# A change to a kernel

A Trainium2 kernel in raw Bass for eight cores. Each change is traced through the code before it is run; then its result is given, and at the end why.

## The inputs

From the reference program:

~~~python
kernel_name = 'mk_recurrent_d1_jaxref_1024_19e06c'
def setup_inputs(seed: int = 0):
    np.random.seed(seed)
    _w = jnp.asarray
    def _L0_attn_setup():
        import jax, jax.numpy as jnp
        import numpy as np
        EMBED_DIM = 1024
        NUM_HEADS = 16
        CONTEXT = 250
        MAX_PERIOD = 10000.0
        HEAD_DIM = EMBED_DIM // NUM_HEADS
        def _apply_rope(q, k):
            B, H, T, D = q.shape
            ds = jnp.arange(D // 2, dtype=jnp.float32)
            freqs = jnp.exp(ds * (-np.log(MAX_PERIOD) * 2.0 / D))
            ts = jnp.arange(T, dtype=jnp.float32)
            ang = ts[:, None] * freqs[None, :]
            cos = jnp.cos(ang)
            sin = jnp.sin(ang)
            def rot(x):
                xr = x.reshape(B, H, T, D // 2, 2)
                xa, xb = (xr[..., 0], xr[..., 1])
                ya = xa * cos - xb * sin
                yb = xa * sin + xb * cos
                return jnp.stack([ya, yb], axis=-1).reshape(B, H, T, D)
            return (rot(q), rot(k))
        key = jax.random.key(seed)
        k1, k2, k3 = jax.random.split(key, 3)
        B, T = (2, 2048)
        query = jax.random.normal(k1, (B, T, EMBED_DIM), jnp.float32)
        in_proj_w = jax.random.normal(k2, (3 * EMBED_DIM, EMBED_DIM), jnp.float32) * EMBED_DIM ** (-0.5)
        out_proj_w = jax.random.normal(k3, (EMBED_DIM, EMBED_DIM), jnp.float32) * EMBED_DIM ** (-0.5)
        return {'query': query, 'in_proj_w': in_proj_w, 'out_proj_w': out_proj_w}
    _L0_attn_in = _L0_attn_setup()
    def _L0_ffn_setup():
        import jax, jax.numpy as jnp
        import numpy as np
        import math
        D_IN = 1024
        FEATURES = (4096, 4096, 1024)
        BATCH, SEQ = (8, 2048)
        def _conn_dense(kernel_bool, x):
            w = jnp.where(kernel_bool, jnp.float32(1.0), jnp.float32(-1.0))
            return x @ w
        key = jax.random.key(seed)
        kx, kk0, kk1, kk2 = jax.random.split(key, 4)
        x = jax.random.normal(kx, (BATCH, SEQ, D_IN), dtype=jnp.float32)
        k0 = jax.random.randint(kk0, (2 * D_IN, FEATURES[0]), 0, 2).astype(jnp.bool_)
        k1 = jax.random.randint(kk1, (FEATURES[0], FEATURES[1]), 0, 2).astype(jnp.bool_)
        k2 = jax.random.randint(kk2, (FEATURES[1], FEATURES[2]), 0, 2).astype(jnp.bool_)
        s0 = jnp.asarray(1.0 / math.sqrt(2 * D_IN), dtype=jnp.float32)
        s1 = jnp.asarray(1.0 / math.sqrt(FEATURES[0]), dtype=jnp.float32)
        s2 = jnp.asarray(1.0 / math.sqrt(FEATURES[1]), dtype=jnp.float32)
        return {'x': x, 'k0': k0, 'k1': k1, 'k2': k2, 's0': s0, 's1': s1, 's2': s2}
    _L0_ffn_in = _L0_ffn_setup()
    _d = {
        "L0_attn_query": _L0_attn_in["query"],
        "L0_attn_in_proj_w": _L0_attn_in["in_proj_w"],
        "L0_attn_out_proj_w": _L0_attn_in["out_proj_w"],
        "L0_ffn_k0": _L0_ffn_in["k0"],
        "L0_ffn_k1": _L0_ffn_in["k1"],
        "L0_ffn_k2": _L0_ffn_in["k2"],
        "L0_ffn_s0": _L0_ffn_in["s0"],
        "L0_ffn_s1": _L0_ffn_in["s1"],
        "L0_ffn_s2": _L0_ffn_in["s2"],
    }
    _x0 = _d["L0_attn_query"]
    _d["L0_attn_query"] = jax.random.normal(jax.random.fold_in(jax.random.key(seed), 1), (8, 2048, 1024), dtype=_x0.dtype)
    del _x0
    return _d
~~~

## The kernel

This version passes the check below. Parts that the changes do not touch are left out, as marked.

~~~python
import numpy as np
import ml_dtypes
import concourse.bass as bass
import concourse.mybir as mybir
from concourse.bass_utils import run_bass_kernel_spmd
F32 = mybir.dt.float32
F16 = mybir.dt.float16
BF16 = mybir.dt.bfloat16
F8 = mybir.dt.float8e4
U8 = mybir.dt.uint8
U16 = mybir.dt.uint16
U32 = mybir.dt.uint32
AF = mybir.ActivationFunctionType
ALU = mybir.AluOpType
T_SEQ = 2048
DM = 1024
NB = 4
NEG_BIG = -1.0e30
H2_SCALE = 2.0 ** -10
F1_ORDER = [1, 6, 2, 7, 5, 4, 3]
FT_ORDER = [1, 2, 6, 7, 4, 5, 3]
FT_OUT = {2: "c11", 4: "c21", 5: "c22", 3: "c12"}
QUAD_OF = {"c11": "a11", "c21": "a21", "c22": "a22", "c12": "a12"}
F2_ORDERS = [[1, 2, 5, 6, 7, 4, 3]] + [[1, 5, 2, 6, 7, 4, 3]] * (NB - 2) + [[1, 5, 6, 7, 4, 3, 2]]
OUTPUTS = [["c11", "c22", "c21", "c12"]] * (NB - 1) + [["c22", "c21", "c12", "c11"]]
OUTPUT_OF = {2: "c11", 7: "c22", 4: "c21", 3: "c12"}
QUAD = dict(a11=0, a21=1, a12=2, a22=3, s2=4, s3=5, s4=6)
LEFT = {1: "a11", 2: "a12", 3: "s4", 4: "a22", 5: "a21", 6: "s2", 7: "s3"}
BANK = {1: 0, 2: 0, 6: 1, 7: 1, 4: 1, 5: 2, 3: 2}
RAW = {1: 0, 2: 2, 3: 3}
TSUM = {5: 0, 6: 1, 7: 2, 4: 3}
FIRST_F = 8
ROUNDS = ["f q f k f".split()] * 2 + ["f q f k f v".split()] * 4 + ["f q f v k f v".split(), "f q v f k f v".split()]
LN_SLOT = [4, 17, 30, 43]
WP_ORDER = [("qk", 0), ("qk", 1), ("v", 0), ("v", 1), ("qk", 2), ("qk", 3), ("qk", 4), ("qk", 5), ("qk", 6),
            ("v", 2), ("v", 3), ("qk", 7)]
WP_CASTS = {-1: 2, 0: 3, 1: 5, 2: 6, 3: 7, 4: 8, 5: 9, 6: 12, 7: 12}
KEPT0 = 8
WO_TILE = [0, 2, 3, 1]
OP_BEFORE = [{2: [0], 3: [1], 7: [2], 8: [3], 10: [4], 11: [5], 12: [6], 13: [7]}] * (NB - 1)
OP_BEFORE += [{2: [0], 3: [1], 8: [2], 9: [3], 10: [4], 11: [5], 12: [6], 13: [7]}]
def out_tile(b, n):
    th, fh = {"c11": (0, 0), "c22": (1, 1), "c21": (1, 0), "c12": (0, 1)}[OUTPUTS[b][n // 2]]
    return 2 * th + n % 2, fh
def build_nc():
    nc = bass.Bass("TRN2", target_bir_lowering=False, dynamic_dma_scratch_size=4096)
    dx = nc.dram_tensor("x", [T_SEQ, DM], F32, kind="ExternalInput")
    dwp = nc.dram_tensor("wp", [16, 128, 2048], F32, kind="ExternalInput")
    dk0a = nc.dram_tensor("k0a", [8, 128, 4096], U8, kind="ExternalInput")
    dk0b = nc.dram_tensor("k0b", [8, 128, 4096], U8, kind="ExternalInput")
    dk1 = nc.dram_tensor("k1", [8, 4, 128, 4096], U8, kind="ExternalInput")
    dk2 = nc.dram_tensor("k2", [4, 2, 128, 4096], U8, kind="ExternalInput")
    dmask = nc.dram_tensor("c_mask", [128, 384], F32, kind="ExternalInput")
    dsc = nc.dram_tensor("sc", [128, 3], F32, kind="ExternalInput")
    dident = nc.dram_tensor("c_ident", [128, 128], F16, kind="ExternalInput")
    dcos = nc.dram_tensor("c_cos", [128, T_SEQ], F32, kind="ExternalInput")
    dsin = nc.dram_tensor("c_sin", [128, T_SEQ], F32, kind="ExternalInput")
    dout = nc.dram_tensor("out", [T_SEQ, DM], F32, kind="ExternalOutput")
    dw0 = nc.dram_tensor("w0s", [8, 128, 4096], U8, kind="Internal")
    dw1 = nc.dram_tensor("w1s", [8, 4, 128, 4096], U8, kind="Internal")
    dw2 = nc.dram_tensor("w2s", [4, 2, 128, 4096], U8, kind="Internal")
    dwb = nc.dram_tensor("wps", [16, 128, 2048], BF16, kind="Internal")
    def sbuf(name, shape, dtype):
        return nc.alloc_sbuf_tensor(name, shape, dtype)
    def at(name, shape, dtype, base, off):
        return nc.alloc_sbuf_tensor_at(name, shape, dtype, offset=nc.lookup_mloc(base).addr + off)
    xn = sbuf("xn", [128, 8 * 512], F16)
    h1 = sbuf("h1", [128, 7 * 4096], F16)
    h2 = sbuf("h2", [128, 4 * 4096], F16)
# ... lines 70 to 77 left out
    xr = sbuf("xr", [128, 1024], F16)
# ... lines 79 to 81 left out
    s1h = [at(f"s1h_{i}", [128, 512], F16, s1[i], 0) for i in range(2)]
    s2h = [at(f"s2h_{i}", [128, 512], F16, s2[i], 0) for i in range(2)]
    s3h = [at(f"s3h_{i}", [128, 512], F16, s3[i], 0) for i in range(2)]
# ... lines 85 to 98 left out
    Pb = [at(f"P{i}", [128, 1536], F16, att, 6144 + i * 3072) for i in range(2)]
    PT = [at(f"PT{i}", [128, 3072], F16, att, 12288 + i * 6144) for i in range(2)]
# ... lines 101 to 106 left out
    ps = [nc.alloc_psum_tensor(f"ps{i}", [128, 512], F32) for i in range(8)]
    def sem(name):
        return nc.alloc_semaphore(name)
# ... lines 110 to 131 left out
    s_pt = [[sem(f"dma_probT{i}_{h}") for h in range(2)] for i in range(2)]
    s_xT = sem("dma_xT")
    s_hT = {q: [sem(f"dma_h2T_{q}_{c}") for c in range(2)] for q in ("c11", "c21", "c22", "c12")}
# ... lines 135 to 139 left out
    p_av = sem("pe_av")
# ... lines 141 to 144 left out
    a_c11 = sem("act_c11")
    a_r22 = sem("act_c22")
    a_r21 = sem("act_c21")
    a_r12 = sem("act_c12")
# ... lines 149 to 169 left out
    v_xn = sem("dve_ln_norm")
# ... lines 171 to 188 left out
    v_p = sem("dve_prob")
# ... lines 190 to 193 left out
    for i in range(16):
        swmask += [2 * i + 1, 2 * i]
    def wg(b, g):
        return 10 * b + g
    def wg2(b, c):
        return 10 * b + 8 + c
    def f1_done(b, g, m):
        return 7 * wg(b, g) + F1_ORDER.index(m) + 1
    def ft_done(b, G, m, c):
        return 70 * b + 14 * G + 2 * FT_ORDER.index(m) + c + 1
    def ft_unit(t):
        G, u = divmod(t, 14)
        return G, FT_ORDER[u // 2], u % 2
    def ft_bank(G, m, c):
        return 2 * ((G + (m in (6, 7, 4))) % 2) + c
    def av_bank(b, c):
        if b == 0:
            return 7
        G, u = divmod(6 * c + 9, 14)
        return ft_bank(G, 1 if 4 <= u < 10 else 6, 1)
    def hT_done(b, G, q, c):
        return s_hT[q][c], 16 * (4 * (b - 1) + G + 1)
    def score_bank(b, j, hh):
        return (4 if b else 3) + 2 * j + hh
    def f2_done(b, c, m):
        return 7 * wg2(b, 0) + 2 * F2_ORDERS[b].index(m) + c + 1
    ring = {}
    ring_loads = [0] * 8
    def ring_add(key, slot):
        ring_loads[slot] += 1
        ring[key] = (slot, ring_loads[slot])
# ... lines 225 to 237 left out
        for G in range(4):
# ... lines 239 to 246 left out
    def ring_wait(e, key):
        slot, count = ring[key]
        e.wait_ge(s_F[slot], 16 * count)
    def ring_tile(key):
        return ringF[ring[key][0]]
    conv_no = {}
    for b in range(1, NB):
        for G in range(4):
# ... lines 255 to 262 left out
    def wp_tile(kind, j):
        return j % 2 if kind == "qk" else 2 + j % 2
    def wp_row(kind, j):
        return {"qk": j, "v": 8 + j, "wo": 12 + j}[kind]
# ... lines 267 to 286 left out
    def cast_no(b, n):
        return 12 * b + n + 1
    def phase_a():
        f = v = 0
        for r in range(-1, 8):
            for kind in ROUNDS[r] if r >= 0 else ["f"] * FIRST_F:
                yield kind, r, f if kind == "f" else v if kind == "v" else r
                f += kind == "f"
                v += kind == "v"
    def x3_tile(g):
        return first[0] if g == 0 else ringP[g % 2]
    def x2_tile(g):
        return first[1] if g == 0 else ringP[2]
    def y_tile(g):
        return first[2] if g == 0 else ringP[3]
    def quad(h, name):
        return h[:, QUAD[name] * 4096:(QUAD[name] + 1) * 4096]
    def first_col(b, i):
        return max(0, 2 - i) * 128 if b == 0 else 0
    def silu_sem(b, n):
        return {"c11": a_c11, "c22": a_r22, "c21": a_r21, "c12": a_r12}[OUTPUTS[b][n // 2]], wg2(b, n % 2) + 1
    def pt_done(b, s):
        c, h = divmod(s, 2)
        return s_pt[c % 2][h], 16 * (4 * b + c // 2 + 1)
    def ring_key_free(key):
        kind = key[0]
# ... lines 313 to 341 left out
    with nc.Block() as block:
        @block.sync
        def _(e):
            held = {}
            def load(key, src):
                slot, _n = ring[key]
                for s, val in held.get(slot, []):
                    e.wait_ge(s, val)
                e.dma_start(ringF[slot][:], src).then_inc(s_F[slot], 16)
                held[slot] = ring_key_free(key)
            def load_seq(n):
                key = ring_seq[n]
                if key[0] == "d":
                    if key[1] == 1:
                        e.wait_ge(s_dst[key[2] % 4], 16 * 2)
                    load(key, dw0.ap()[key[2]])
                elif key[0] == "f1":
                    _k, b, g, m = key
                    if m in RAW:
                        load(key, dk1.ap()[g, RAW[m]])
                    else:
                        load(key, dw1.ap()[g, TSUM[m]])
                else:
                    _k, b, m, i = key
                    if m in RAW:
                        load(key, dk2.ap()[RAW[m], i])
                    else:
                        load(key, dw2.ap()[TSUM[m], i])
            def load_r(g, qi):
                load(("r", g, qi), dk1.ap()[g, qi])
            def prob_transpose(b, s):
                c, h = divmod(s, 2)
                e.wait_ge(v_p, 32 * b + 2 * s + 2)
                if 8 * b + c >= 2:
                    e.wait_ge(p_av, 8 * b + c - 1)
                dst = PT[c % 2][:, h * 1536:(h + 1) * 1536].rearrange("p (n t) -> p n t", n=12)
                e.dma_start_transpose(dst, Pb[s % 2][:]).then_inc(s_pt[c % 2][h], 16)
            def h2_transpose(b, t):
                G, m, c = ft_unit(t)
                if m not in FT_OUT:
                    return
                q = FT_OUT[m]
                w_no = wg(b, 2 * G + c)
                e.wait_ge({"c11": a_c11, "c21": a_r21, "c22": a_r22, "c12": a_r12}[q], w_no + 1)
                src = {"c11": s3h, "c21": s1h, "c22": s3h, "c12": s2h}[q][c]
                dst = quad(h2, QUAD_OF[q]).rearrange("p (k n) -> p k n", k=16)
                e.dma_start_transpose(dst[:, 4 * G:4 * G + 4, c * 128:c * 128 + 128], src[:]).then_inc(s_hT[q][c], 16)
            def xn_transpose(t):
                e.wait_ge(v_xn, t + 1)
                j = t % 4
                dst = xn[:].rearrange("p (c n) -> p c n", c=8)[:, :, j * 128:(j + 1) * 128]
                e.dma_start_transpose(dst, xr[:]).then_inc(s_xT, 16)
            def load_q(b, kind, j):
                t = WO_TILE[j] if kind == "wo" else wp_tile(kind, j)
                if kind == "qk":
                    if j >= 2:
                        e.wait_ge(p_qk, 16 * b + 2 * (j - 2) + 2)
                    else:
                        e.wait_ge(p_op, 8 * b - (0 if j else 2))
                elif kind == "v":
                    if j >= 2:
                        e.wait_ge(p_v, 8 * b + 4)
                    else:
                        e.wait_ge(p_op, 8 * b - (0 if j else 2))
                elif t == 0:
                    e.wait_ge(p_qk, 16 * b + 14)
                elif t == 1:
                    e.wait_ge(p_qk, 16 * b + 16)
                else:
                    e.wait_ge(p_v, 8 * b + 8)
                if b == 1 or b == 2 and kind != "wo":
                    e.wait_ge(s_pst[t], 16 * p_seen[(b, kind, j)])
                if b == 2:
                    e.wait_ge(s_pst[t], 16 * p_stores[t])
                e.dma_start(ringP[t][:].bitcast(BF16), dwb.ap()[wp_row(kind, j)]).then_inc(s_Q[t], 16)
            def load_tables(b):
                if b:
                    e.wait_ge(a_av, 8 * b)
                cols = slice(b * 512, (b + 1) * 512)
                e.dma_start(cosb[:], dcos.ap()[:, cols]).then_inc(s_tab, 16)
                e.dma_start(sinb[:], dsin.ap()[:, cols]).then_inc(s_tab, 16)
# ... lines 423 to 434 left out
                    e.dma_start(mask[:], dmask.ap()).then_inc(s_mask, 16)
            for g in range(2):
                for qi in (3, 1, 0, 2):
                    load_r(g, qi)
            k2_seq = list(K2_SLOT)
            k2_at = {43: [0], 47: [1], 48: [2], 49: [3], 50: [4], 54: [5], 55: [6], 56: [7]}
            for b in range(NB):
                base = 78 * (b - 1)
                if b:
                    load_seq(base + 8)
                    load_seq(base + 9)
                    for r in range(8):
                        if r in (1, 2, 3, 5, 6, 7):
                            load_seq(base + 8 + [0, 2, 3, 4, 0, 5, 6, 7][r])
                        if b >= 2 and r < 6 or 4 <= r < 6:
                            load_q(b, "qk", r + 2)
                        if r == 5:
                            load_q(b, "v", 2)
                            load_q(b, "v", 3)
                    for j in range(4):
                        load_q(b, "wo", j)
                for t in range(58 if b else 57):
                    g, pos = divmod(t, 7)
                    if b:
                        if t >= 2:
                            h2_transpose(b, t - 2)
                            if t % 2 == 0:
                                load_seq(base + 14 + t)
                                load_seq(base + 15 + t)
                    elif g < 8:
                        if pos == 1 and g + 2 < 8:
                            load_r(g + 2, 0)
                        elif pos == 5 and g + 2 < 8:
                            load_r(g + 2, 1)
                        elif pos == 6 and g + 2 < 8:
                            load_r(g + 2, 2)
                        elif pos == 0 and 1 <= g < 7:
                            load_r(g + 1, 3)
                    if t % 3 == 0 and 1 <= t // 3 <= 16:
                        prob_transpose(b, t // 3 - 1)
                    for j in range(4):
                        if b + 1 < NB and t == LN_SLOT[j] + 4:
                            xn_transpose(4 * (b + 1) + j)
                    if b == 0:
                        for i in k2_at.get(t, []):
                            load(("k2",) + k2_seq[i], dk2.ap()[k2_seq[i][0], k2_seq[i][1]])
                if b + 1 < NB:
                    load_tables(b + 1)
                if b == 0:
                    for n in range(8):
                        load_seq(n)
                    e.wait_ge(s_t2, 16 * 8)
                    for i in range(2):
                        e.wait_ge(s_t1[i], 16 * 4)
                        e.wait_ge(s_t3[i], 16 * 4)
                        e.wait_ge(s_t4[i], 16 * 4)
                    e.wait_ge(s_w2, 16 * 4)
                else:
                    for pos in range(7):
                        if b + 1 < NB and pos == 5:
                            load_q(b + 1, "qk", 0)
                            load_q(b + 1, "v", 0)
                        if b + 1 < NB and pos == 6:
                            load_q(b + 1, "qk", 1)
                            load_q(b + 1, "v", 1)
                        for n in (base + 72 + 2 * pos, base + 73 + 2 * pos):
                            if n < len(ring_seq):
                                load_seq(n)
            for n in range(8):
                tt, fh = out_tile(NB - 1, n)
                e.wait_ge(v_out, 8 * (NB - 1) + n + 1)
                rows = slice((NB - 1) * 512 + tt * 128, (NB - 1) * 512 + (tt + 1) * 128)
                e.dma_start(dout.ap()[rows, fh * 512:fh * 512 + 512], ob[n % 4][:]).then_inc(s_fin[n % 4], 16)
            for i in range(4):
                e.wait_ge(s_out[i], 16 * 2 * (NB - 1))
                e.wait_ge(s_fin[i], 16 * 2)
        @block.gpsimd
        def _(e):
            for i in range(2):
                e.memset(Pb[i][:], 0.0).then_inc(g_set, 1)
            e.memset(eps[:], 1e-5).then_inc(g_set, 1)
            def load_stage(b, n):
                kind, j = WP_ORDER[n]
                if n >= 4:
                    e.wait_ge(a_cast, cast_no(b, n - 4))
                elif b:
                    m = [1, 5, 2, 4][n]
                    e.wait_ge(p_w, f2_done(0, 1, m))
                    e.wait_ge(v_h2, 4 if n >= 2 else 3)
                elif n >= 2:
                    e.wait_ge(v_xn, 2 * (n - 1))
                e.dma_start(stage[n % 4][:], dwp.ap()[wp_row(kind, j)]).then_inc(s_stage[n % 4], 16)
            def store_p(b, n):
                kind, j = WP_ORDER[n]
                t = wp_tile(kind, j)
                e.wait_ge(a_cast, cast_no(b, n))
                e.dma_start(dwb.ap()[wp_row(kind, j)], ringP[t][:].bitcast(BF16)).then_inc(s_pst[t], 16)
# ... lines 532 to 544 left out
            def load_x(t):
                if t > 4:
                    e.wait_ge(v_xn, t)
                e.dma_start(xb[:], dx.ap()[t * 128:(t + 1) * 128, :]).then_inc(s_x, 16)
            def load_wo(j):
# ... lines 550 to 562 left out
            def store_w2(w, i):
# ... lines 564 to 573 left out
                else:
                    e.wait_ge(a_t4w, i + 1)
                    e.dma_start(dw2.ap()[3, i], ring_tile(("k2", 2, i))[:]).then_inc(s_w2b, 16)
                    return
                e.dma_start(dw2.ap()[w, i], src[:, i * 2048:(i + 1) * 2048].bitcast(U8)).then_inc(s, 16)
            def load_ob(b, n):
                tt, fh = out_tile(b, n)
# ... lines 581 to 591 left out
            def store_out(b, n):
                tt, fh = out_tile(b, n)
                e.wait_ge(v_out, 8 * b + n + 1)
                rows = slice(b * 512 + tt * 128, b * 512 + (tt + 1) * 128)
                e.dma_start(dout.ap()[rows, fh * 512:fh * 512 + 512], ob[n % 4][:]).then_inc(s_out[n % 4], 16)
# ... lines 597 to 669 left out
        def _(e):
            bank_free = {}
            def wait_bank(bk):
                if bk in bank_free:
                    e.wait_ge(*bank_free[bk])
            def ln_transposes(t):
                bk = 7 - t % 2
                e.wait_ge(v_xn, t + 1)
                if t >= 2:
                    e.wait_ge(a_xT, t - 1)
                src = xr0 if t % 2 else xr
                for c in range(8):
                    ins = e.transpose(ps[bk][:].bitcast(F16)[:, c * 128:(c + 1) * 128],
                                      src[:, c * 128:(c + 1) * 128], ident[:])
                ins.then_inc(p_xT, 1)
                bank_free[bk] = (a_xT, t + 1)
# ... lines 686 to 702 left out
            def wait_p(b, kind, j):
                n = WP_ORDER.index((kind, j)) if kind != "wo" else 0
                if kind == "wo" and b == 0:
                    e.wait_ge(s_P[WO_TILE[j]], 16)
                elif kind != "wo" and (b == 0 or b == 1 and n < KEPT0):
                    e.wait_ge(a_cast, cast_no(b, n))
                else:
                    t = WO_TILE[j] if kind == "wo" else wp_tile(kind, j)
                    e.wait_ge(s_Q[t], 16 * q_count[(b, kind, j)])
            def qk_unit(b, g, isk):
                bk = 3 + isk
                wait_bank(bk)
                wait_p(b, "qk", g)
                w = ringP[wp_tile("qk", g)][:].bitcast(BF16)
                for kc in range(8):
                    col = (isk * 8 + kc) * 128
                    ins = e.matmul(ps[bk][:], w[:, col:col + 128], xn[:, kc * 512:kc * 512 + 512],
                                   start=kc == 0, stop=kc == 7)
                ins.then_inc(p_qk, 1)
                bank_free[bk] = (v_rope, 16 * b + 2 * g + isk + 1)
            def v_unit(b, g):
                half, tt = divmod(g, 4)
                bk = 5 + g % 2
                wait_bank(bk)
                wait_p(b, "v", 2 * half)
                wait_p(b, "v", 2 * half + 1)
                for kc in range(8):
                    w = ringP[wp_tile("v", 2 * half + kc // 4)][:].bitcast(BF16)
                    ins = e.matmul(ps[bk][:], xn[:, kc * 512 + tt * 128:kc * 512 + tt * 128 + 128],
                                   w[:, kc % 4 * 512:kc % 4 * 512 + 512], start=kc == 0, stop=kc == 7)
                ins.then_inc(p_v, 1)
                bank_free[bk] = (a_v, 8 * b + g + 1)
# ... lines 735 to 751 left out
            def attend(b, c):
# ... lines 753 to 758 left out
                for i in range(4):
                    f = first_col(b, i)
                    for o in range(f, 384, 128):
                        kt = 4 * b + i - 2 + o // 128
                        for hh in range(2):
                            h = 2 * c + hh
                            blk = (i * 2 + hh) * 384 + o
                            ins = e.matmul(ps[bk][hh * 64:hh * 64 + 64, i * 128:(i + 1) * 128],
                                           vv[kt % 6][:, h * 64:h * 64 + 64],
                                           PT[c % 2][:, blk:blk + 128], start=o == f, stop=o == 256)
                ins.then_inc(p_av, 1)
                bank_free[bk] = (a_av, 8 * b + c + 1)
            def unit(b, t):
# ... lines 772 to 854 left out
            def product2(b, c, m):
# ... lines 856 to 859 left out
                if b and m in (1, 2, 4):
                    e.wait_ge(*hT_done(b, 3, {1: "c11", 2: "c12", 4: "c22"}[m], c))
                if c == 0:
                    if b == 0 and m == 1:
                        e.wait_ge(a_c11, wg(b, 7) + 1)
                    elif b == 0 and m == 2:
                        e.wait_ge(a_r12, wg(b, 7) + 1)
                    elif b == 0 and m == 4:
                        e.wait_ge(a_r22, wg(b, 7) + 1)
                    elif m in (5, 6, 7, 3):
                        e.wait_ge(v_h2, 4 * b + {5: 1, 6: 2, 7: 3, 3: 4}[m])
# ... lines 871 to 929 left out
            for b in range(NB):
                if b == 0:
                    e.wait_ge(a_xT, 4)
                else:
                    e.wait_ge(s_xT, 16 * 4 * b)
                for kind, _r, j in phase_a():
                    if kind == "f":
# ... lines 937 to 956 left out
        def _(e):
            def ln_inv(t):
                o = 16 * (t % 2)
                e.wait_ge(v_stat, t + 1)
                e.activation(lnst[:, o + 14:o + 15], lnst[:, o + 13:o + 14], AF.Ln, bias=eps[:]).then_inc(a_ln, 1)
                e.wait_ge(a_ln, t + 1)
                e.activation(lnst[:, o + 15:o + 16], lnst[:, o + 14:o + 15], AF.Exp, scale=-0.5).then_inc(a_inv, 1)
            def ln_evict(t):
                e.wait_ge(p_xT, t + 1)
                dst = xn[:].rearrange("p (c n) -> p c n", c=8)[:, :, t * 128:(t + 1) * 128]
                src = ps[7 - t % 2][:].bitcast(F16).rearrange("p (c n) -> p c n", c=8)
                e.copy(dst, src).then_inc(a_xT, 1)
            def cast(b, n):
                kind, j = WP_ORDER[n]
# ... lines 971 to 982 left out
            def f0_evict(b, g, u):
                k = 4 * g + u
                kh, fc = divmod(u, 2)
                e.wait_ge(p_f0, 32 * b + k + 1)
                dst = h1[:, 0:16384].rearrange("p (kh th kc n) -> p kh th kc n", kh=2, th=2, kc=16)[:, kh, :, 2 * g + fc]
                e.activation(dst, ps[k % 3][:].rearrange("p (th n) -> p th n", th=2), AF.Relu,
                             scale=sg[:, 0:1]).then_inc(a_f0, 1)
            def exps(b, s, j):
                i = 2 * (s % 2) + j
                n = 32 * b + 2 * s + j
                f = first_col(b, i)
                if j == 0 and 16 * b + s >= 2:
                    e.wait_ge(*(pt_done(b, s - 2) if s >= 2 else pt_done(b - 1, s + 14)))
                for hh in range(2):
                    e.wait_ge(v_ttr, 2 * n + hh + 1)
                    dst = Pb[s % 2][:, (2 * j + hh) * 384 + f:(2 * j + hh) * 384 + 384]
                    src = Tb[n % 2][:, hh * 384 + f:hh * 384 + 384]
                    col = 2 * (n % 4) + hh
                    e.activation(dst, src, AF.Exp, bias=mng[:, col:col + 1], scale=-1.0,
                                 accum_out=sums[:, col:col + 1]).then_inc(a_exp, 1)
            def av_evict(b, c):
                e.wait_ge(p_av, 8 * b + c + 1)
                e.copy(qT[:, c * 512:(c + 1) * 512], ps[av_bank(b, c)][:]).then_inc(a_av, 1)
            def h2_part(name, g):
                return quad(h2, name)[:, g * 512:(g + 1) * 512]
            def ft_evict(b, t):
                G, m, c = ft_unit(t)
                w_no = wg(b, 2 * G + c)
                if m == 1:
                    e.wait_ge(p_w, ft_done(b, G, 1, c))
                    e.wait_ge(a_r21, w_no - 1)
                    if G:
                        e.wait_ge(*hT_done(b, G - 1, "c21", c))
                    e.copy(s1[c][:], ps[ft_bank(G, 1, c)][:]).then_inc(a_s1, 1)
                elif m == 2:
                    e.wait_ge(p_w, ft_done(b, G, 2, c))
                    if G:
                        e.wait_ge(*hT_done(b, G - 1, "c22", c))
                    e.activation(s3h[c][:], ps[ft_bank(G, 2, c)][:], AF.Relu, scale=sg[:, 1:2]).then_inc(a_c11, 1)
                elif m == 4:
                    e.wait_ge(d_c21, w_no + 1)
                    e.activation(s1h[c][:], s1[c][:], AF.Relu, scale=sg[:, 1:2]).then_inc(a_r21, 1)
                elif m == 5:
                    e.wait_ge(d_c22, w_no + 1)
                    e.activation(s3h[c][:], s3[c][:], AF.Relu, scale=sg[:, 1:2]).then_inc(a_r22, 1)
                elif m == 3:
                    e.wait_ge(d_c12, w_no + 1)
                    e.activation(s2h[c][:], s2[c][:], AF.Relu, scale=sg[:, 1:2]).then_inc(a_r12, 1)
            def f1_evict(b, g, m):
                w_no = wg(b, g)
                par = w_no % 2
                if m == 1:
                    e.wait_ge(p_w, f1_done(b, g, 1))
                    if w_no >= 2:
                        e.wait_ge(a_r21, w_no - 1)
                    e.copy(s1[par][:], ps[0][:]).then_inc(a_s1, 1)
                elif m == 2:
                    e.wait_ge(p_w, f1_done(b, g, 2))
                    e.activation(h2_part("a11", g), ps[0][:], AF.Relu, scale=sg[:, 1:2]).then_inc(a_c11, 1)
                elif m == 5:
                    e.wait_ge(d_c22, w_no + 1)
                    e.activation(h2_part("a22", g), s3[par][:], AF.Relu, scale=sg[:, 1:2]).then_inc(a_r22, 1)
                elif m == 4:
                    e.wait_ge(d_c21, w_no + 1)
                    e.activation(h2_part("a21", g), s1[par][:], AF.Relu, scale=sg[:, 1:2]).then_inc(a_r21, 1)
                elif m == 3:
                    e.wait_ge(d_c12, w_no + 1)
                    e.activation(h2_part("a12", g), s2[par][:], AF.Relu, scale=sg[:, 1:2]).then_inc(a_r12, 1)
            def t_cast(g, which, half):
                cols = slice(half * 2048, half * 2048 + 2048)
                if which == 2:
                    t, s, bias, scale = x2_tile(g), a_t2, 3.0, -2.0
                else:
                    t, s, bias, scale = ring_tile(("r", g, 2)), a_t4, -4.0, 2.0
                e.wait_ge(v_x4, g + 1)
                e.activation(t[:, cols].bitcast(F8), t[:, cols], AF.Copy, bias=bias, scale=scale,
                             saturate=False).then_inc(s, 1)
            def silu(b, m, c, src):
                n = 2 * OUTPUTS[b].index(OUTPUT_OF[m]) + c
                gn = 8 * b + n
                if gn >= 2:
                    e.wait_ge(v_out, gn - 1)
                s, _v = silu_sem(b, n)
                e.activation(gb[n % 2][:], src, AF.Silu, scale=fin[:]).then_inc(s, 1)
            def w2_cast(which, i):
                if which == 2:
                    w, s, bias, scale = quad(h1, "s4")[:, i * 2048:(i + 1) * 2048].bitcast(U8), a_t2w, 3.0, -2.0
                else:
                    w, s, bias, scale = ring_tile(("k2", 2, i))[:], a_t4w, -4.0, 2.0
                e.wait_ge(v_x4w, i + 1)
                e.activation(w.bitcast(F8), w, AF.Copy, bias=bias, scale=scale, saturate=False).then_inc(s, 1)
# ... lines 1074 to 1080 left out
            for b in range(NB):
                done = 0
                for kind, r, j in phase_a():
                    if kind == "f":
                        f0_evict(b, j // 4, j % 4)
                    if kind == "v":
                        e.wait_ge(p_v, 8 * b + j + 1)
                        half, tt = divmod(j, 4)
                        e.copy(vv[(4 * b + tt) % 6][:, half * 512:half * 512 + 512],
                               ps[5 + j % 2][:]).then_inc(a_v, 1)
                    if done < min(WP_CASTS[r], 12 if b == 0 else KEPT0 if b == 1 else 0) and (r >= 0 or j >= 4):
                        cast(b, done)
                        done += 1
                if b == 0:
                    t_cast(0, 2, 0)
                    t_cast(0, 2, 1)
                for t in range(57):
                    if t and b:
                        ft_evict(b, t - 1)
                    elif t:
                        f1_evict(b, (t - 1) // 7, F1_ORDER[(t - 1) % 7])
                    g, pos = divmod(t, 7)
                    s, r = divmod(t, 3)
                    if s < 16 and r < 2:
                        exps(b, s, r)
                    if t % 6 == 3 and t >= 9:
                        av_evict(b, (t - 9) // 6)
                    for j in range(4):
                        if b + 1 < NB and t == LN_SLOT[j] + 1:
                            ln_inv(4 * (b + 1) + j)
                    if b == 0 and g < 8:
                        if pos < 2:
                            t_cast(g, 4, pos)
                        elif g + 1 < 8:
                            if pos in (4, 5):
                                t_cast(g + 1, 2, pos - 4)
                for k in range(14):
                    m, c = F2_ORDERS[b][k // 2], k % 2
                    w_no = wg2(b, c)
                    if m == 1:
                        e.wait_ge(p_w, f2_done(b, c, 1))
                        e.wait_ge(a_r21, w_no - 1)
                        if b:
                            e.wait_ge(*hT_done(b, 3, "c21", c))
                        e.copy(s1[c][:], ps[3 * c][:]).then_inc(a_s1, 1)
                    elif m == 2:
                        e.wait_ge(p_w, f2_done(b, c, 2))
# ... lines 1128 to 1140 left out
        def _(e):
            own = 0
            def mark(ins):
                nonlocal own
                ins.then_inc(v_own, 1)
                own += 1
            def settle():
                e.wait_ge(v_own, own)
            def ln_stat(t, buf, dma, count):
                o = 16 * (t % 2)
                e.wait_ge(dma, count)
                if t >= 2:
                    e.wait_ge(a_inv, t - 1)
                mark(e.bn_stats(lnst[:, o:o + 6], buf[:, 0:512]))
                mark(e.bn_stats(lnst[:, o + 6:o + 12], buf[:, 512:1024]))
                settle()
                e.bn_aggr(lnst[:, o + 12:o + 14], lnst[:, o:o + 12]).then_inc(v_stat, 1)
            def ln_norm(t, buf):
                o = 16 * (t % 2)
                e.wait_ge(a_inv, t + 1)
                dst = xr
                if t < 4:
                    if t >= 2:
                        e.wait_ge(p_xT, t - 1)
                    if t % 2:
                        dst = xr0
                elif t == 4:
                    e.wait_ge(p_xT, 4)
                else:
                    e.wait_ge(s_xT, 16 * (t - 4))
                e.tensor_scalar(dst[:], buf[:], lnst[:, o + 12:o + 13], lnst[:, o + 15:o + 16],
                                op0=ALU.subtract, op1=ALU.mult).then_inc(v_xn, 1)
            def diff(dst, plus2, minus, done):
                mark(e.tensor_tensor(dst.bitcast(U16), plus2.bitcast(U16), minus.bitcast(U16), op=ALU.subtract))
                settle()
                e.tensor_scalar(dst.bitcast(U32), dst.bitcast(U32), 6, None,
                                op0=ALU.logical_shift_left).then_inc(done, 1)
            def or2(t):
                mark(e.tensor_scalar(t.bitcast(U32), t.bitcast(U32), 0x02020202, None, op0=ALU.bitwise_or))
                settle()
            def conv0(g):
                ring_wait(e, ("a", g))
                ring_wait(e, ("b", g))
                a = ring_tile(("a", g))[:]
                b2 = ring_tile(("b", g))[:]
                or2(b2)
                diff(a, b2, a, v_d0)
            def signs(dst, src, done):
                e.tensor_scalar(dst, src, 7, 0xB8B8B8B8, op0=ALU.logical_shift_left,
                                op1=ALU.bitwise_xor).then_inc(done, 1)
            def conv(key):
                if key not in conv_no:
                    return
                ring_wait(e, key)
                w = ring_tile(key)[:].bitcast(U32)
                signs(w, w, v_conv)
# ... lines 1197 to 1252 left out
            def rope(b, g, isk):
# ... lines 1254 to 1264 left out
                settle()
                e.tensor_add(dst, tr[:], sw[:]).then_inc(v_rope, 1)
            def h1_sums(b, g):
                cols = slice(g * 512, (g + 1) * 512)
# ... lines 1269 to 1280 left out
            def h2_sums(part, b):
# ... lines 1282 to 1285 left out
                def done(m):
                    return ft_done(b, 3, m, 1) if b else f1_done(b, 7, m)
                if b == 0:
                    for s in (a_c11, a_r21, a_r22):
                        e.wait_ge(s, wg(b, 6 + part // 3) + 1)
                else:
                    for q in ("c11", "c21", "c22"):
# ... lines 1293 to 1304 left out
                else:
# ... lines 1306 to 1311 left out
                    if b == 0:
                        e.wait_ge(a_r12, wg(b, 7) + 1)
                    else:
                        for c in range(2):
                            e.wait_ge(*hT_done(b, 3, "c12", c))
                    e.wait_ge(p_w, done(4))
                    e.tensor_sub(t4, t2, a12).then_inc(v_h2, 1)
            def ft_combine(b, t):
                G, m, c = ft_unit(t)
                if m in (6, 7, 4, 5, 3):
                    if m == 6 and G:
                        e.wait_ge(*hT_done(b, G - 1, "c12", c))
                    elif m == 7:
                        e.wait_ge(*hT_done(b, G, "c11", c))
                    bank = ft_bank(G, m, c)
                    combine(b, wg(b, 2 * G + c), m, bank - {6: 1, 7: 1, 4: 1, 5: 2, 3: 2}[m], ft_done(b, G, m, c))
            def combine(b, w_no, m, bk, done):
                par = w_no % 2
                e.wait_ge(p_w, done)
                if m == 6:
                    e.wait_ge(a_s1, w_no + 1)
                    if w_no >= 2:
                        e.wait_ge(a_r12, w_no - 1)
                    e.tensor_add(s2[par][:], s1[par][:], ps[bk + 1][:]).then_inc(d_s2, 1)
                elif m == 7:
                    if w_no >= 2:
                        e.wait_ge(a_r22, w_no - 1)
                    e.tensor_add(s3[par][:], s1[par][:], ps[bk + 1][:]).then_inc(d_s3, 1)
                elif m == 5:
# ... lines 1341 to 1359 left out
            def scale_p(b, s, j):
# ... lines 1361 to 1367 left out
                for hh in range(2):
                    pr = Pb[s % 2][:, (2 * j + hh) * 384 + f:(2 * j + hh) * 384 + 384]
                    col = 2 * (n % 4) + hh
                    ins = e.tensor_scalar_mul(pr, pr, rec[:, col:col + 1])
                ins.then_inc(v_p, 1)
            def finish(b, n):
                gn = 8 * b + n
                s, val = silu_sem(b, n)
                e.wait_ge(s, val)
                e.wait_ge(p_op, gn + 1)
                e.tensor_mul(gb[n % 2][:], gb[n % 2][:], ps[6 + n % 2][:]).then_inc(v_mul, 1)
                e.wait_ge(s_ob[n % 4], 16 * (2 * b + n // 4 + 1))
                e.wait_ge(v_mul, gn + 1)
                e.tensor_add(ob[n % 4][:], gb[n % 2][:], ob[n % 4][:]).then_inc(v_out, 1)
            def w2_raw(qi, i, area, m):
                e.wait_ge(p_w, f1_done(0, 7, m))
                ring_wait(e, ("k2", qi, i))
                return e.tensor_scalar(quad(h1, area)[:, i * 2048:(i + 1) * 2048].bitcast(U32),
                                       ring_tile(("k2", qi, i))[:].bitcast(U32), 7, 0xB8B8B8B8,
                                       op0=ALU.logical_shift_left, op1=ALU.bitwise_xor)
            def w2_t1(i):
                r11, r12 = ring_tile(("k2", 0, i))[:], ring_tile(("k2", 1, i))[:]
                ring_wait(e, ("k2", 1, i))
                e.wait_ge(v_b2, 1)
                or2(r12)
                mark(e.tensor_tensor(r11.bitcast(U16), r12.bitcast(U16), r11.bitcast(U16), op=ALU.subtract))
                settle()
                e.wait_ge(p_w, f1_done(0, 7, 7))
                e.tensor_scalar(quad(h1, "s3")[:, i * 2048:(i + 1) * 2048].bitcast(U32), r11.bitcast(U32), 6, None,
                                op0=ALU.logical_shift_left).then_inc(v_t1w, 1)
            def w2_x(i):
                r11, r12, r21, r22 = [ring_tile(("k2", qi, i))[:] for qi in range(4)]
                x2 = quad(h1, "s4")[:, i * 2048:(i + 1) * 2048]
                ring_wait(e, ("k2", 3, i))
                e.wait_ge(p_w, f1_done(0, 7, 3))
                mark(e.tensor_tensor(x2.bitcast(U16), r11.bitcast(U16), r22.bitcast(U16), op=ALU.subtract))
                settle()
                e.wait_ge(v_b2, 2 + i)
                e.tensor_tensor(r21.bitcast(U16), r21.bitcast(U16), x2.bitcast(U16), op=ALU.add).then_inc(v_x4w, 1)
            def w2_t3(i):
                r12, r22 = ring_tile(("k2", 1, i))[:], ring_tile(("k2", 3, i))[:]
                mark(e.tensor_tensor(r12.bitcast(U16), r12.bitcast(U16), r22.bitcast(U16), op=ALU.subtract))
                settle()
                e.tensor_scalar(r12.bitcast(U32), r12.bitcast(U32), 6, None,
                                op0=ALU.logical_shift_left).then_inc(v_t3w, 1)
                e.wait_ge(v_x4w, i + 1)
                signs(r22.bitcast(U32), r22.bitcast(U32), v_r22w)
# ... lines 1415 to 1432 left out
            for b in range(NB):
# ... lines 1434 to 1517 left out
                for k in range(14):
                    m, c = F2_ORDERS[b][k // 2], k % 2
                    w_no = wg2(b, c)
                    if m == 6:
                        if b:
                            e.wait_ge(*hT_done(b, 3, "c12", c))
                        combine(b, w_no, 6, 3 * c, f2_done(b, c, 6))
                    elif m == 7:
                        if b:
                            e.wait_ge(*hT_done(b, 3, "c22", c))
                        combine(b, w_no, 7, 3 * c, f2_done(b, c, 7))
                        combine(b, w_no, 5, 3 * c, f2_done(b, c, 5))
# ... lines 1530 to 1548 left out
    def k0_layout(k):
        return np.ascontiguousarray(
            k.reshape(8, 128, 2, 8, 2, 128).transpose(3, 1, 2, 4, 0, 5).reshape(8, 128, 4096))
# ... lines 1552 to 1572 left out
def kernel(L0_attn_query, L0_attn_in_proj_w, L0_attn_out_proj_w,
           L0_ffn_k0, L0_ffn_k1, L0_ffn_k2, L0_ffn_s0, L0_ffn_s1, L0_ffn_s2):
    x, shared = _prep(L0_attn_query, L0_attn_in_proj_w, L0_attn_out_proj_w,
                      L0_ffn_k0, L0_ffn_k1, L0_ffn_k2,
                      L0_ffn_s0, L0_ffn_s1, L0_ffn_s2)
    nc = build_nc()
    in_maps = [dict(shared, x=np.ascontiguousarray(x[c])) for c in range(8)]
    res = run_bass_kernel_spmd(nc, in_maps, core_ids=list(range(8)))
    return np.stack([np.asarray(r["out"], np.float32) for r in res.results],
                    axis=0)
~~~

## The check

Each version is built for the chip and then run in the instruction-level simulator with its race detector on. The run must end, and the outputs must be finite and agree with the reference within bounds. A version can fail by a data race, a semaphore race, a deadlock, NaN or inf, wrong values, a read of memory that it has not written, or a refusal by the build. The simulator fills memory that was never written with NaN and refuses most reads of bytes that still belong to an earlier tile.

## Change 1, to the kernel above

~~~diff
--- before.py
+++ after.py
@@ -376,16 +376,6 @@
                     e.wait_ge(p_av, 8 * b + c - 1)
                 dst = PT[c % 2][:, h * 1536:(h + 1) * 1536].rearrange("p (n t) -> p n t", n=12)
                 e.dma_start_transpose(dst, Pb[s % 2][:]).then_inc(s_pt[c % 2][h], 16)
-            def h2_transpose(b, t):
-                G, m, c = ft_unit(t)
-                if m not in FT_OUT:
-                    return
-                q = FT_OUT[m]
-                w_no = wg(b, 2 * G + c)
-                e.wait_ge({"c11": a_c11, "c21": a_r21, "c22": a_r22, "c12": a_r12}[q], w_no + 1)
-                src = {"c11": s3h, "c21": s1h, "c22": s3h, "c12": s2h}[q][c]
-                dst = quad(h2, QUAD_OF[q]).rearrange("p (k n) -> p k n", k=16)
-                e.dma_start_transpose(dst[:, 4 * G:4 * G + 4, c * 128:c * 128 + 128], src[:]).then_inc(s_hT[q][c], 16)
             def xn_transpose(t):
                 e.wait_ge(v_xn, t + 1)
                 j = t % 4
@@ -453,14 +443,12 @@
                             load_q(b, "v", 3)
                     for j in range(4):
                         load_q(b, "wo", j)
-                for t in range(58 if b else 57):
+                for t in range(57):
                     g, pos = divmod(t, 7)
                     if b:
-                        if t >= 2:
-                            h2_transpose(b, t - 2)
-                            if t % 2 == 0:
-                                load_seq(base + 14 + t)
-                                load_seq(base + 15 + t)
+                        if t >= 2 and t % 2 == 0:
+                            load_seq(base + 14 + t)
+                            load_seq(base + 15 + t)
                     elif g < 8:
                         if pos == 1 and g + 2 < 8:
                             load_r(g + 2, 0)
@@ -1028,6 +1016,16 @@
                 elif m == 3:
                     e.wait_ge(d_c12, w_no + 1)
                     e.activation(s2h[c][:], s2[c][:], AF.Relu, scale=sg[:, 1:2]).then_inc(a_r12, 1)
+            def h2_transpose(b, t):
+                G, m, c = ft_unit(t)
+                if m not in FT_OUT:
+                    return
+                q = FT_OUT[m]
+                w_no = wg(b, 2 * G + c)
+                e.wait_ge({"c11": a_c11, "c21": a_r21, "c22": a_r22, "c12": a_r12}[q], w_no + 1)
+                src = {"c11": s3h, "c21": s1h, "c22": s3h, "c12": s2h}[q][c]
+                dst = quad(h2, QUAD_OF[q]).rearrange("p (k n) -> p k n", k=16)
+                e.dma_start_transpose(dst[:, 4 * G:4 * G + 4, c * 128:c * 128 + 128], src[:]).then_inc(s_hT[q][c], 16)
             def f1_evict(b, g, m):
                 w_no = wg(b, g)
                 par = w_no % 2
@@ -1103,6 +1101,8 @@
                     s, r = divmod(t, 3)
                     if s < 16 and r < 2:
                         exps(b, s, r)
+                    if t and b:
+                        h2_transpose(b, t - 1)
                     if t % 6 == 3 and t >= 9:
                         av_evict(b, (t - 9) // 6)
                     for j in range(4):
~~~

### Trace

1. The diff, hunk by hunk.
 - SP loses the helper `h2_transpose`: reads `s3h`/`s1h`/`s2h`, writes `h2`, increments `s_hT[q][c]` by 16.
 - The SP loop becomes `range(57)`; the call `h2_transpose(b, t - 2)` goes, and the paired `load_seq` calls stay.
 - ACT gains the same helper after `ft_evict`.
 - ACT calls `h2_transpose(b, t - 1)` after `exps` when `t and b`.

2. Are all units still transposed? ACT runs t=1..56, so units 0..55; formerly SP ran t=2..57, also units 0..55. Unit 2 is G=0, m=2, c=0 (c11), issued at t=3. Unit 30 is G=2, m=2, c=0, issued at t=31. Unit 55 is G=3, m=3, c=1, issued at t=56. Every `s_hT[q][c]` still gains 16 per G, matching `16 * (4 * (b - 1) + G + 1)`: 16 at b=1, G=0 and 192 at b=3, G=3. The dropped trip t=57 is odd, had no loads, and 57//3=19 exceeds 16.

3. Are the ring loads unchanged? Even t from 2 to 56 still call `load_seq(base + 14 + t)` and the next index. For b=1, t=2 this gives 16 and 17; t=56 gives 70 and 71; the later loop starts at 72. `load` carries its own waits from `held`; `ring_key_free` is partly left out and unchanged.

4. Does the source hold ACT's finished result? At t=3 `ft_evict(1, 2)` writes `s3h[0]` and increments `a_c11`. The transpose then waits for `w_no + 1` = 11 on that semaphore. It is an ACT increment already ahead in the queue, so it is met and orders the DMA read.

5. Could a source be overwritten during its DMA? `s3h` is next written at m=5, which waits `d_c22`; DVE's m=7 combine has waited `hT_done(b, G, "c11", c)` before producing that sum. At the next G, m=2 waits c22 and m=1 waits c21; m=6 waits c12 on DVE. After G=3, the F2 code waits c21 for m=1, c12 for m=6 and c22 for m=7. These DMA completion waits still name the same semaphores and hold from either issuer.

6. Is the destination free? The c11 write into `h2` at b=2, G=0 follows `a_c11`, whose eviction waits `p_w` at `ft_done(2, 0, 2, 0)`, after block 1's product2 units. The Trainium skill's TensorE page says matmuls complete in program order, so the old `h2` reads are finished.

7. Can ACT block itself? `exps` at the same t now precedes the transpose. DVE needs c11 at unit 14G+6, four units after its production at 14G+2, while `exps(t)` needs scores of about step t and an earlier probability transpose. `rowmax` and `scores` are left out, but the printed distances show no cycle. ACT's m=1 wait for c21 concerns a DMA issued earlier on ACT. No deadlock appears.

8. Did `xn_transpose` rely on SP having run `h2_transpose`? It waits `v_xn`; `ln_norm` waits `a_inv`, and ACT reaches `ln_inv` only after the last `p_v` wait of phase A. In `ROUNDS[7]` the last v follows the last q, k and f, so the old `xn` reads are closed.

9. Which transposes remain on SP? `prob_transpose` runs at t=3,6,..,48, and `xn_transpose` at t=8,21,34,47 when b<3. At b=1, t=3, SP issues probability slot 0 after `v_p` reaches 34, while ACT issues c11 after `a_c11` reaches 11. Is either held for the other's completion? `prob_transpose` waits `v_p` and `p_av`; `h2_transpose` waits only `a_c11`, `a_r21`, `a_r22` or `a_r12`. `exps` waits `pt_done(b, s - 2)`, leaving newer probability transposes outstanding, and does not order `xn_transpose` at all.

10. The same overlap recurs mid-loop. At t=21 SP can issue slot 6 and an `xn` transpose; ACT issues unit 20 (m=7, no transpose) then, but unit 22 (c21) at t=23 with no wait for `s_xT`. The Trainium skill's DMA page says transposes from SP and ACT in flight together silently corrupt both destinations, and the later stream must wait for the earlier one's full count. No printed wait supplies that exclusion. The destinations `PT`, `xn` and `h2` are distinct bytes, so ordinary address overlap is not the cause.

11. Weighing: counts, source reuse and destination reuse close. The surviving fault is the unordered pair of crossbar transpose streams, first reachable in block 1 near t=3. Whether the simulator's detector covers crossbar exclusivity is not shown, so a pass remains substantial. The forecast is an ordering failure reported as a race; if the detector looks only at bytes, the version passes.

Verdict before the run: it fails with a data race (chance of passing: 42 in 100).

### Result

The version failed with a data race.

~~~text
RaceCondition: Serialization hazard (transpose DMA then transpose DMA): the earlier instruction completes at semaphore $159 >= 80 and engine Activation has only waited for $159 >= 64 when the current instruction issues; two descriptor streams (different issuing engines or SWDGE queues) may have crossbar transposes in flight at the same time. On trn2 both complete with status ok while whole source rows can land in the wrong columns of both destinations. Make that engine wait for the value the earlier instruction completes at, its full completion count: a smaller count, or waiting only until the earlier instruction has issued, is not enough.
Earlier instruction:
I-362 :  SP DmaTransposeAnt out=[dt.float16@PT0_67_set:[[3072, 128], [128, 12], [1, 128]]] in=[dt.float16@P0_65_set:[[1536, 128], [1, 1536]]] tile_src_rows=16 tile_src_cols=128  update:S[dma_probT0_0]+=16
Current instruction:
I-12108 : ACT DmaTransposeAnt out=[dt.float16@h2_set:[[16384, 128], [256, 4], [1, 128]]] in=[dt.float16@s3h_0_47_set:[[512, 128], [1, 512]]] tile_src_rows=16 tile_src_cols=128  update:S[dma_h2T_c11_0]+=16
~~~

## Trying a fix

Steps 9 and 10 found it. The earlier instruction is SP's `prob_transpose` into `PT0`, completing at $159 >= 80; ACT's `h2_transpose` from `s3h_0` had waited only for 64. One stream must issue every transpose, so the probability and `xn` transposes move to ACT too.

~~~diff
--- before.py
+++ after.py
@@ -370,16 +370,4 @@
             def load_r(g, qi):
                 load(("r", g, qi), dk1.ap()[g, qi])
-            def prob_transpose(b, s):
-                c, h = divmod(s, 2)
-                e.wait_ge(v_p, 32 * b + 2 * s + 2)
-                if 8 * b + c >= 2:
-                    e.wait_ge(p_av, 8 * b + c - 1)
-                dst = PT[c % 2][:, h * 1536:(h + 1) * 1536].rearrange("p (n t) -> p n t", n=12)
-                e.dma_start_transpose(dst, Pb[s % 2][:]).then_inc(s_pt[c % 2][h], 16)
-            def xn_transpose(t):
-                e.wait_ge(v_xn, t + 1)
-                j = t % 4
-                dst = xn[:].rearrange("p (c n) -> p c n", c=8)[:, :, j * 128:(j + 1) * 128]
-                e.dma_start_transpose(dst, xr[:]).then_inc(s_xT, 16)
             def load_q(b, kind, j):
                 t = WO_TILE[j] if kind == "wo" else wp_tile(kind, j)
@@ -459,9 +447,4 @@
                         elif pos == 0 and 1 <= g < 7:
                             load_r(g + 1, 3)
-                    if t % 3 == 0 and 1 <= t // 3 <= 16:
-                        prob_transpose(b, t // 3 - 1)
-                    for j in range(4):
-                        if b + 1 < NB and t == LN_SLOT[j] + 4:
-                            xn_transpose(4 * (b + 1) + j)
                     if b == 0:
                         for i in k2_at.get(t, []):
@@ -1027,4 +1010,16 @@
                 dst = quad(h2, QUAD_OF[q]).rearrange("p (k n) -> p k n", k=16)
                 e.dma_start_transpose(dst[:, 4 * G:4 * G + 4, c * 128:c * 128 + 128], src[:]).then_inc(s_hT[q][c], 16)
+            def prob_transpose(b, s):
+                c, h = divmod(s, 2)
+                e.wait_ge(v_p, 32 * b + 2 * s + 2)
+                if 8 * b + c >= 2:
+                    e.wait_ge(p_av, 8 * b + c - 1)
+                dst = PT[c % 2][:, h * 1536:(h + 1) * 1536].rearrange("p (n t) -> p n t", n=12)
+                e.dma_start_transpose(dst, Pb[s % 2][:]).then_inc(s_pt[c % 2][h], 16)
+            def xn_transpose(t):
+                e.wait_ge(v_xn, t + 1)
+                j = t % 4
+                dst = xn[:].rearrange("p (c n) -> p c n", c=8)[:, :, j * 128:(j + 1) * 128]
+                e.dma_start_transpose(dst, xr[:]).then_inc(s_xT, 16)
             def f1_evict(b, g, m):
                 w_no = wg(b, g)
@@ -1115,4 +1110,9 @@
                             if pos in (4, 5):
                                 t_cast(g + 1, 2, pos - 4)
+                    if t % 3 == 0 and 1 <= t // 3 <= 16:
+                        prob_transpose(b, t // 3 - 1)
+                    for j in range(4):
+                        if b + 1 < NB and t == LN_SLOT[j] + 4:
+                            xn_transpose(4 * (b + 1) + j)
                 for k in range(14):
                     m, c = F2_ORDERS[b][k // 2], k % 2
~~~

Every printed DMA transpose now comes from ACT, so no second stream remains; counts, sources, destinations and waits stay. The new risk is a deadlock: ACT holds at `v_p` and `v_xn` inside its step. Its evictions, `exps` and casts of that step precede the calls, and DVE likely needs nothing later. A second risk is a load on SP that leaned on the removed waits. Both rest on left-out lines, yet a pass is likelier. Chance of passing: 80 in 100.

The patched version passed the check.

The run confirms that the patched version meets no reported hazard and that its ACT-side waits cause no deadlock; it was not run on a chip. The patch cures the fault and keeps `h2_transpose` on ACT. It gives up SP waiting on `v_p`, `p_av` and `v_xn` beside ACT's work: ACT now holds there itself. "DVE likely needs nothing later" was a guess at left-out lines. "One stream must issue every transpose" was stricter than the rule: two streams may both transpose if the later stream's first transpose waits for the earlier stream's full completion count. No other printed place needs mending.

## Why change 1 failed

The deciding rule comes from the message and the Trainium skill's DMA page: a later stream's first transpose must wait for the earlier stream's full completion count. Before the change all three helpers issued on SP, so there was one stream and no such wait was needed. Results on a chip can be wrong: that page reports measured silent corruption of both destinations on trn2.

The trace in hindsight. The forecast of a data race was right. Step 10 decided it, from the pair set up in step 9, and both findings hold.

Step 9's `pt_done(b, s - 2)` is incomplete for the decisive trip, where s=1 takes `pt_done(b - 1, s + 14)`; the finding stands. Its "does not order `xn_transpose` at all" holds for direct waits. An indirect order through DVE, where `ln_norm` waits `s_xT`, depends on left-out lines.

Step 7 leans on the omitted `rowmax` and `scores`. The first result settles step 11's doubt: the detector does check transpose streams, not only bytes. The patched version passed with every printed DMA transpose on ACT.

To carry over. When a DMA transpose moves to another issuing engine, list every transpose that any other engine or queue still issues and look for a wait on the earlier stream's full completion count before the later stream's transpose issues. Disjoint destinations do not remove this hazard on trn2.
